# A change to a kernel

A Trainium2 kernel in raw Bass. Each change is traced through the code before it is run; then its result is given, and at the end why.

## The inputs

From the reference program:

~~~python
kernel_name = 'mk_conv_preact_d4_conv_nhwc32_r2_df3bb2'
~~~

The reference program's inputs, by name, type and shape:

~~~text
x: float32 [32, 32, 32, 32]
L0_conv_weight: float32 [1, 32, 32, 32, 32, 9]
L0_conv_bias_p: float32 [1, 32, 32, 32]
L0_conv_gamma: float32 [32]
L0_conv_beta: float32 [32]
L1_conv_weights: float32 [32, 32, 32, 32, 3, 3]
L2_conv_weight: float32 [1, 32, 32, 32, 32, 9]
L2_conv_bias_p: float32 [1, 32, 32, 32]
L2_conv_gamma: float32 [32]
L2_conv_beta: float32 [32]
L3_conv_weight: float32 [32, 32, 560, 32]
L3_conv_idx_a: int32 [496]
L3_conv_idx_b: int32 [496]
~~~

## The kernel

This version passes the check below. Parts that the changes do not touch are left out, as marked.

~~~python
from contextlib import ExitStack
import concourse.bass as bass
from concourse import mybir
F32 = mybir.dt.float32
F16 = mybir.dt.float16
BF16 = mybir.dt.bfloat16
I32 = mybir.dt.int32
ALU = mybir.AluOpType
ACT = mybir.ActivationFunctionType
X = mybir.AxisListType.X
P = 128
B = C = H = W = 32
G = 4
V = 32 // G
TAPS = 3
STATE = V * W * B
BLOCK = W * B
BLOCKS = 8
PIECES = 4
COLS = W // PIECES
CHUNKS = BLOCKS * PIECES
KINDS = 3
REACH = TAPS * C
CHUNK = KINDS * COLS * REACH
PIECE = COLS * B
ABS_DVE = 2048
SLOTS = 8
FIRST_SLOT = (0, 0, 4)
FRONT = 8
PE_SUMS = (((0, 3), (3, 6)), ((0, 4), (4, 8)))
DVE_SQUARES = 5
XSLOTS = 4
GN_COUNT = C * H * 2
BN_COUNT = B * H * W
GN_EPS = 1e-5
BN_EPS = 1e-5
HALF_SCALE = 1024.0
MASKS = 2
PAIRS = W * (W - 1) // 2
FEATS = 2 * W + PAIRS
PT = 4
TILED = PT * P
SQUARES = TILED - PAIRS
C4 = 4
NK = V * C // C4
POS = G * C4
FCOL = POS * B
PART = C * B
KPART = C // C4
GROUP = 4
NGROUP = NK // GROUP
WSLOTS = 4
WSTEP = PT * POS * W
HALF = GROUP // 2
GT = GROUP * PT
GCOLS = GROUP * C4 * B
OWN = G // 2 * C4 * W
STEP = WSTEP + OWN
HCOLS = HALF * C4 * B
ASLOTS = 2
BSLOTS = 4
FSLOTS = 8
LSLOTS = 3
TILES = NK * PT
PILED = 6
PHALF = PART // 2
def build(nc, x, w_conv, bias, gamma_beta, w_pairs, mats, sel_rows, sel_index, split, out):
    ctx = ExitStack()
    with ctx:
        def sb(name, shape, dt):
            return ctx.enter_context(nc.sbuf_tensor(name, shape, dt))
        def sem(name):
            return ctx.enter_context(nc.semaphore(name))
        def sems(name, n):
            return [sem(f"{name}{i}") for i in range(n)]
        state_a = sb("state_a", [P, STATE + BLOCK], F32)
        state_b = sb("state_b", [P, STATE + BLOCK], F32)
        wring = sb("wring", [P, SLOTS, CHUNK], F32)[:, :, :]
        signs = sb("signs", [P, PIECES, CHUNK], F16)[:, :, :]
        near = sb("near", [P, PIECES, PIECE], F32)[:, :, :]
        beyond = sb("beyond", [P, PIECES, PIECE], F32)[:, :, :]
        nothing = sb("nothing", [P, PIECE], F32)[:, :]
        xn_ring = sb("xn_ring", [P, XSLOTS, PIECE], F32)
        bias_sb = [sb(f"bias{m}", [P, BLOCKS * W], F32) for m in range(2)]
        gb_sb = sb("gb_sb", [P, 4], F32)
        mats_sb = sb("mats_sb", [P, 5, P], F32)
        same_half, everywhere, same_channel, same_pair, identity = (mats_sb[:, n, :] for n in range(5))
        stats = sb("stats", [P, 6, 512], F32)
        red = stats[:, 0:2, :]
        mean, rstd, tmp_a, tmp_b = (stats[:, n, :] for n in range(2, 6))
        MB = BLOCKS * B
        sums = stats[:, 0:2, :].rearrange("p s n -> p (s n)")
        sums_sq = state_a[:, STATE:STATE + BLOCK]
        abs_sums = sb("abs_sums", [P, 2 * CHUNKS], F32)
        row_sums = sb("row_sums", [P, BLOCKS * W], F32)
        square_sums = sb("square_sums", [P, 2 * BLOCKS], F32)
        abs_sum = sb("abs_sum", [P, 1], F32)
        sc = sb("sc", [P, 32], F32)
        relu_sums = sb("relu_sums", [P, BLOCKS], F32)
        sel = sb("sel", [P, TILED], F16)
        row_id = sb("row_id", [P, 1], F32)
        unused = sb("unused", [P, CHUNK - ABS_DVE], BF16)
        as_f32 = signs.rearrange("p s n -> p (s n)").bitcast(F32)
        rest = as_f32[:, CHUNK:CHUNK + PIECES * PIECE].rearrange("p (j n) -> p j n", j=PIECES)
        sq_row = as_f32[:, 3 * CHUNK // 2:3 * CHUNK // 2 + BLOCK].rearrange("p (h n) -> p h n", h=2)
        sq_out = stats[:, 0, :]
        sel_i = as_f32[:, 0:TILED].bitcast(I32)
        flat = wring.rearrange("p s n -> p (s n)")
        first = SLOTS // 2 * CHUNK
        wsteps = flat[:, first:first + WSLOTS * STEP].rearrange("p (s n) -> p s n", s=WSLOTS)
        own_x = flat[:, 0:2 * GCOLS].rearrange("p (u n) -> p u n", u=2)
        first = 2 * GCOLS
        parts = flat[:, first:first + 4 * PART].bitcast(F16).rearrange("p (s g n) -> p s g n", s=2, g=G)
        flat16 = signs.rearrange("p s n -> p (s n)")
        hi_lo = flat16[:, 0:4 * PART].rearrange("p (s k n) -> p s k n", s=2, k=2)
        ring = flat16[:, 4 * PART:4 * PART + GROUP * FCOL].rearrange("p (s n) -> p s n", s=GROUP)
        feats = state_b[:, 0:FSLOTS * FCOL].rearrange("p (s n) -> p s n", s=FSLOTS)
        left = state_b[:, FSLOTS * FCOL:(FSLOTS + LSLOTS) * FCOL].rearrange("p (s n) -> p s n", s=LSLOTS)
        BESIDE = (FSLOTS + LSLOTS) * FCOL
        xn = state_b[:, BESIDE:BESIDE + 2 * PART].rearrange("p (s n) -> p s n", s=2)
        psum = ctx.enter_context(nc.psum_tensor("psum", [P, 8, 512], F32))
        x_in = sems("x_in", BLOCKS)
        consts_in = sem("consts_in")
        mats_in = sem("mats_in")
        nothing_set = sem("nothing_set")
        sel_made = sem("sel_made")
        w_in = sems("w_in", SLOTS)
        signs_made = sem("signs_made")
        sums_cleared = sem("sums_cleared")
        abs_made = sem("abs_made")
        conv_done = sem("conv_done")
        piece_begun = sem("piece_begun")
        bank_free = sems("bank_free", 2)
        near_made = sem("near_made")
        beyond_in = sems("beyond_in", PIECES)
        rest_made = sem("rest_made")
        centred = sem("centred")
        xn_made = sem("xn_made")
        hi_made = sem("hi_made")
        front_made = sem("front_made")
        norm_made = sems("norm_made", 3)
        squares = sems("squares", 4)
        gn_red = sems("gn_red", 4)
        piled = sem("piled")
        gn_red_pool = sems("gn_red_pool", 2)
        halved = sem("halved")
        gn_acc = sems("gn_acc", 4)
        gn_sums = sems("gn_sums", 4)
        gn_ready = sems("gn_ready", 4)
        row_squared = sem("row_squared")
        row_summed = sem("row_summed")
        state_done = sems("state_done", 3)
        abs_red = sems("abs_red", 2)
        abs_total = sems("abs_total", 2)
        rows_summed = sem("rows_summed")
        rows_squared = sem("rows_squared")
        bn_sums_in = sems("bn_sums_in", 2)
        bn_sums = sems("bn_sums", 2)
        bn_affine = sems("bn_affine", 2)
        relu_made = sems("relu_made", 2)
        masks_made = sems("masks_made", 2)
        masked = sems("masked", 2)
        relu_red = sems("relu_red", 2)
        relu_total = sems("relu_total", 2)
        inverse = sem("inverse")
        root = sem("root")
# ... lines 167 to 177 left out
        half_in = sem("half_in")
        split_out = sems("split_out", V)
        parts_in = sems("parts_in", V)
        ring_made = sem("ring_made")
        pairs_in = sems("pairs_in", WSLOTS)
        step_begun = sem("step_begun")
        own_copied = sem("own_copied")
# ... lines 185 to 193 left out
        def blk(t, m):
            return t[:, m * BLOCK:(m + 1) * BLOCK]
        def rows_of(t, e):
            return t[:, e * 512:(e + 1) * 512]
        def normed(layer, m, j):
            aux = states[layer][1]
            first = (m + 1) * BLOCK + j * PIECE
            return aux[:, first:first + PIECE]
        def at(e):
            return (e % 2, e // 2) if e < FRONT else divmod(e, PIECES)
        def order(m, j):
            return 2 * j + m if m < 2 else PIECES * m + j
        def needed(n):
            m, j = divmod(n, PIECES)
            return order(min(m + 1, BLOCKS - 1), j)
        def slot(layer, n):
            return (n + FIRST_SLOT[layer]) % (PIECES if layer == 1 else SLOTS)
        def loads(layer, n):
            if layer == 0:
                return n // SLOTS + 1
            if layer == 1:
                return CHUNKS // SLOTS + n // PIECES + 1
            early = CHUNKS // SLOTS + (CHUNKS // PIECES if slot(2, n) < PIECES else 0)
            return early + n // SLOTS + 1
        def wait_normed(eng, layer, e):
            if layer == 1 and e < FRONT:
                eng.wait_ge(front_made, FRONT + e + 1)
            else:
                eng.wait_ge(norm_made[layer], e + 1 - (FRONT if layer == 1 else 0))
# ... lines 223 to 235 left out
        def halves(layer, e):
            m, j = at(e)
            return normed(layer, m, j).bitcast(F16).rearrange("p (k n) -> p k n", k=2)
        @block.sync
        def _(sp):
            def load_weights(layer, n):
                s = slot(layer, n)
                sp.dma_start(wring[:, s, :], w_conv[layer][n]).then_inc(w_in[s], 16)
            def load_pairs(k):
                sp.dma_start(wsteps[:, k % WSLOTS, :], w_pairs[k]).then_inc(pairs_in[k % WSLOTS], 16)
            def signed(n):
                sp.wait_ge(signs_made, n + 1)
                sp.wait_ge(abs_made, n + 1)
            for m in range(BLOCKS):
                sp.dma_start(blk(state_a, m), blk(x, m)).then_inc(x_in[m], 16)
                if m == 1:
                    sp.dma_start(mats_sb[:, :, :], mats).then_inc(mats_in, 16)
# ... lines 253 to 256 left out
            for n in range(CHUNKS):
                if n < PIECES:
                    signed(CHUNKS - SLOTS + n)
                else:
                    sp.wait_ge(conv_done, CHUNKS + n - PIECES + 1)
                load_weights(1, n)
                if n >= CHUNKS // 2 and n % PIECES == 0:
# ... lines 264 to 266 left out
            for n in range(PIECES, CHUNKS):
                if n < SLOTS:
                    sp.wait_ge(conv_done, 2 * CHUNKS - SLOTS + n + 1)
                else:
                    signed(CHUNKS + n - SLOTS)
# ... lines 272 to 276 left out
            def put_split(i):
                sp.wait_ge(hi_split, i + 1)
                sp.wait_ge(lo_split, i + 1)
                sp.dma_start(split[i].rearrange("k p n -> p k n"), hi_lo[:, i % 2, :, :]).then_inc(split_out[i], 16)
            def get_parts(i):
                sp.wait_ge(split_out[i], 16)
                if i >= 2:
                    sp.wait_ge(ring_made, (i - 1) * KPART)
                for side in range(2):
                    for k in range(2):
                        first = (2 * side + k) * W
                        sp.dma_start(parts[first:first + W, i % 2, :, :],
                                     split[i, k].rearrange("(g w) n -> w g n", g=G)).then_inc(parts_in[i], 16)
# ... lines 290 to 304 left out
            for k in range(NK):
# ... lines 306 to 313 left out
                if k % HALF == 1 and k > HALF:
                    done = k // HALF
                    sp.wait_ge(result_made, 2 + done)
                    cols = slice((done - 1) * HALF * C4 * B, done * HALF * C4 * B)
                    sp.dma_start(out[:, cols], state_a[:, cols]).then_inc(out_sem, 16)
            sp.wait_ge(result_made, 2 + 2 * NGROUP)
            cols = slice((2 * NGROUP - 1) * HALF * C4 * B, 2 * NGROUP * HALF * C4 * B)
            sp.dma_start(out[:, cols], state_a[:, cols]).then_inc(out_sem, 16)
            sp.wait_ge(out_sem, 16 * 2 * NGROUP)
        @block.gpsimd
        def _(pool):
# ... lines 325 to 329 left out
            def xn_of(layer, e, made):
                if layer != 1:
                    pool.wait_ge(norm_made[layer], e - XSLOTS + 1)
                sub, mul = normalise(pool, layer, e)
                sub().then_inc(centred, 1)
                centre[0] += 1
                pool.wait_ge(centred, centre[0])
                mul().then_inc(made, 1)
            def low_half(layer, e):
                pool.wait_ge(hi_made, CHUNKS * (layer // 2) + e + 1)
                hv = halves(layer, e)
                pool.tensor_tensor(hv[:, 1, :], xn_ring[:, e % XSLOTS, :], hv[:, 0, :], ALU.subtract).then_inc(norm_made[layer], 1)
            def copy_near(layer, n):
                m, j = divmod(n, PIECES)
                wait_normed(pool, layer, order(m, j))
                if n >= PIECES:
                    pool.wait_ge(conv_done, CHUNKS * layer + n - PIECES + 1)
                dst, src = near[:, j, :], normed(layer, m, j)
                if layer != 1:
                    dst, src = dst.bitcast(F16), src.bitcast(F16)
                pool.tensor_copy(dst, src).then_inc(near_made, 1)
            halvings = [0]
            def sum_squares(layer, m):
                pool.wait_ge(squares[layer], m + 1)
                sq = blk(states[layer][1], m)
                width = BLOCK // 2
                while width > B:
                    pool.tensor_tensor(sq[:, 0:width], sq[:, 0:width], sq[:, width:2 * width], ALU.add).then_inc(halved, 1)
                    halvings[0] += 1
                    pool.wait_ge(halved, halvings[0])
                    width //= 2
                pool.tensor_tensor(red[:, 1, m * B:(m + 1) * B], sq[:, 0:B], sq[:, B:2 * B], ALU.add).then_inc(gn_red_pool[layer], 1)
            for layer in range(3):
                if layer < 2:
# ... lines 364 to 378 left out
            def copy_ring(k):
                if k % (2 * GROUP) == 0 and k < NK:
                    pool.wait_ge(parts_in[k // GROUP // 2] if k else half_in, 16 * 2 * 2)
                if k == GROUP:
                    pool.wait_ge(parts_in[0], 16 * 2 * 2)
                if k >= GROUP:
                    pool.wait_ge(gathered, (k - GROUP + 1) * PT)
                pool.tensor_copy(ring[:, k % GROUP, :].rearrange("p (g n) -> p g n", g=G),
                                 parts[:, k // KPART % 2, :, k % KPART * C4 * B:(k % KPART + 1) * C4 * B]).then_inc(ring_made, 1)
# ... lines 388 to 400 left out
            for i in range(1, PILED):
                pool.wait_ge(squares[3], i + 1)
                if i > 1:
                    pool.wait_ge(piled, i - 1)
                pool.tensor_tensor(blk(state_b, 0), blk(state_b, 0), blk(state_b, i), ALU.add).then_inc(piled, 1)
            m_op, r_op = (t[:, 0:B].unsqueeze(1).to_broadcast([P, C, B]) for t in (mean, rstd))
            def normalise_part(i):
                if i >= 2:
                    pool.wait_ge(squared, 4 * G * (i - 1))
                    pool.wait_ge(hi_split, i - 1)
                    pool.wait_ge(lo_split, i - 1)
                    pool.wait_ge(own_copied, 4 * G * (i - 1))
                dst, src = (t.rearrange("p (c b) -> p c b", b=B) for t in (xn[:, i % 2, :], state_a[:, i * PART:(i + 1) * PART]))
                pool.tensor_tensor(dst, src, m_op, ALU.subtract).then_inc(part_centred, 1)
                pool.wait_ge(part_centred, i)
                pool.tensor_tensor(dst, dst, r_op, ALU.mult).then_inc(part_made, 1)
# ... lines 417 to 419 left out
            for grp in range(NGROUP):
# ... lines 421 to 425 left out
                copy_own(grp, 1)
                if grp % 2 and grp // 2 + 2 < V:
                    normalise_part(grp // 2 + 2)
            copy_ring(NK)
        CONSTS = 16 * 5
        @block.scalar
        def _(act):
            def take_root(out, inv, nth):
                act.wait_ge(inverse, nth)
                act.activation(out, inv, ACT.Sqrt).then_inc(root, 1)
            def square(layer):
                st, aux = states[layer]
                for m in range(BLOCKS):
                    if layer == 0:
                        act.wait_ge(x_in[m], 16)
                    else:
                        act.wait_ge(state_done[0], m + 1)
                    act.activation(blk(aux, m), blk(st, m), ACT.Square).then_inc(squares[layer], 1)
            def sign_of(layer, n):
                done = CHUNKS * (layer // 2) + n
                act.wait_ge(w_in[slot(layer, n)], 16 * loads(layer, n))
                if done:
                    act.wait_ge(signs_made, done)
                act.activation(unused[:, :], wring[:, slot(layer, n), ABS_DVE:], ACT.Abs, accum_out=abs_sums[:, CHUNKS + n:CHUNKS + n + 1])
                act.activation(signs[:, n % PIECES, :], wring[:, slot(layer, n), :], ACT.Sign).then_inc(signs_made, 1)
            def high_half(layer, e):
                if e < FRONT:
                    act.wait_ge(front_made, FRONT * layer + e + 1)
                else:
                    act.wait_ge(xn_made, (CHUNKS - FRONT) * (layer // 2) + e - FRONT + 1)
                act.activation(halves(layer, e)[:, 0, :], xn_ring[:, e % XSLOTS, :], ACT.Copy).then_inc(hi_made, 1)
            def load_beyond(layer, n):
                m, j = divmod(n, PIECES)
                wait_normed(act, layer, needed(n))
                for quad, other in ((0, m + 1), (G - 1, m - 1)):
                    q = slice(quad * C, (quad + 1) * C)
                    src = normed(layer, other, j)[q, :] if 0 <= other < BLOCKS else nothing[q, :]
                    act.dma_start(beyond[q, j, :], src).then_inc(beyond_in[j], 16)
            def used(layer, n):
                if n >= PIECES:
                    act.wait_ge(conv_done, CHUNKS * layer + n - PIECES + 1)
            def square_half(layer, e):
                m = layer // 2
                if e or m:
                    act.wait_ge(rows_squared, 2 * BLOCKS * m + e)
                act.wait_ge(bank_free[e % 2], 1 + BLOCKS * layer + e // 2 + 1)
                act.activation(sq_out, rows_of(states[layer][1], e), ACT.Square,
                               accum_out=square_sums[:, e:e + 1]).then_inc(rows_squared, 1)
            def square_row(e):
                act.wait_ge(bank_free[e % 2], 1 + BLOCKS + e // 2 + 1)
                if e >= 2:
                    act.wait_ge(row_summed, e - 1)
                act.activation(sq_row[:, e % 2, :], rows_of(state_b, e), ACT.Square).then_inc(row_squared, 1)
            act.wait_ge(nothing_set, 1)
            for layer in range(3):
                scratch = states[layer][1]
                if layer < 2:
                    square(layer)
                if layer == 0:
                    act.wait_ge(sums_cleared, 1)
                    act.wait_ge(sel_made, 1)
                if layer == 2:
                    act.wait_ge(conv_done, CHUNKS * 2)
                    act.wait_ge(row_summed, 2 * BLOCKS)
                if layer != 1:
                    for n in range(2):
                        sign_of(layer, n)
                width = MB if layer < 2 else 512
                take_root(rstd[:, 0:width], tmp_a[:, 0:width], (1, 3, 4)[layer])
                if layer == 1:
                    for n in range(CHUNKS):
                        m, j = divmod(n, PIECES)
                        used(1, n)
                        load_beyond(1, n)
                        act.activation(rest[:, j, :].rearrange("p (q h b) -> p q h b", q=2, b=B),
                                       state_a[:, 0:STATE].rearrange("p (q h b) -> p q h b", q=BLOCKS, b=B)
                                       [:, 2 * j:2 * j + 2, PIECES * m:PIECES * (m + 1), :], ACT.Copy).then_inc(rest_made, 1)
                        if n > PIECES and j in (1, 2):
                            square_row(2 * (m - 1) + j - 1)
                    for e in range(2 * BLOCKS - 2, 2 * BLOCKS):
                        square_row(e)
                    continue
                m2 = layer // 2
                ready = 0
                for n in range(CHUNKS):
                    upto = min(CHUNKS, needed(n) + 3)
                    for e in range(ready, upto):
                        high_half(layer, e)
                    ready = max(ready, upto)
                    used(layer, n)
                    load_beyond(layer, n)
                    if n >= 2:
                        sign_of(layer, n)
                    if n > PIECES and n % PIECES in (1, 2):
                        square_half(layer, 2 * (n // PIECES - 1) + n % PIECES - 1)
                for e in range(2 * BLOCKS - 2, 2 * BLOCKS):
                    square_half(layer, e)
                take_root(sc[:, 11:12], sc[:, 15:16], (2, 0, 5)[layer])
                for m in range(BLOCKS):
                    act.wait_ge(bn_affine[m2], m + 1)
                    act.activation(blk(scratch, m), blk(scratch, m), ACT.Relu,
                                   accum_out=relu_sums[:, m:m + 1]).then_inc(relu_made[m2], 1)
                for m in range(MASKS, BLOCKS):
                    act.wait_ge(relu_made[m2], m + 1)
                    act.activation(blk(scratch, m), blk(scratch, m), ACT.Sign).then_inc(masks_made[m2], 1)
            for i in range(V):
                act.wait_ge(transposed, i + 1)
                act.activation(blk(state_b, i), blk(state_a, i), ACT.Square).then_inc(squares[3], 1)
            take_root(rstd[:, 0:B], tmp_a[:, 0:B], 6)
            def high(i):
                act.wait_ge(part_made, i + 1)
                if i >= 2:
                    act.wait_ge(split_out[i - 2], 16)
                act.activation(hi_lo[:, i % 2, 0, :], xn[:, i % 2, :], ACT.Copy, scale=HALF_SCALE).then_inc(hi_split, 1)
            def square_own(grp, half, g):
                act.wait_ge(part_made, grp // 2 + 1)
                if grp:
                    act.wait_ge(own_used, GROUP * (grp - 1) + HALF * (half + 1))
                first = grp % 2 * GCOLS + half * HCOLS
                q = g % 2 * 2 * W + W
                act.activation(own_x[q:q + W, g // 2, half * HCOLS:(half + 1) * HCOLS],
                               xn[g * W:(g + 1) * W, grp // 2 % 2, first:first + HCOLS], ACT.Square).then_inc(squared, 1)
            act.wait_ge(half_made, 1)
            act.activation(hi_lo[:, 0, 0, 0:PHALF], xn[:, 0, 0:PHALF], ACT.Copy, scale=HALF_SCALE).then_inc(hi_half, 1)
            act.wait_ge(part_made, 1)
            act.activation(hi_lo[:, 0, 0, PHALF:PART], xn[:, 0, PHALF:PART], ACT.Copy, scale=HALF_SCALE).then_inc(hi_split, 1)
            for g in range(G):
                square_own(0, 0, g)
# ... lines 554 to 568 left out
        def _(dve):
            chain = [0]
            def link(ins):
                chain[0] += 1
                ins.then_inc(dve_chain, 1)
                dve.wait_ge(dve_chain, chain[0])
            def inverse_root(out, var, tmp, eps, nth):
                link(dve.tensor_scalar(var, var, eps, None, ALU.add))
                dve.reciprocal(tmp, var).then_inc(inverse, 1)
                dve.wait_ge(root, nth)
                link(dve.tensor_tensor(tmp, out, out, ALU.mult))
                link(dve.tensor_tensor(tmp, tmp, var, ALU.mult))
                link(dve.tensor_scalar(tmp, tmp, -0.5, 1.5, ALU.mult, ALU.add))
                link(dve.tensor_tensor(out, out, tmp, ALU.mult))
            dve.memset(sc[:, :], 0.0).then_inc(bank_free[0], 1)
            dve.memset(abs_sums[:, :], 0.0).then_inc(sums_cleared, 1)
            dve.memset(row_sums[:, 0:1], 0.0).then_inc(bank_free[1], 1)
            dve.memset(row_sums[:, 1:2], 0.0).then_inc(result_made, 2)
            dve.wait_ge(consts_in, CONSTS)
            dve.tensor_scalar(sel[:, :], sel_i, row_id[:, 0:1], None, ALU.is_equal).then_inc(sel_made, 1)
            def sum_rows(side, src, m, layer):
                dve.tensor_reduce(red[:, side, m * B:(m + 1) * B], blk(src, m).rearrange("p (h b) -> p b h", b=B), X,
                                  ALU.add).then_inc(gn_red[layer], 1)
            for layer in range(3):
                st, scratch = states[layer]
                if layer < 2:
                    for m in range(DVE_SQUARES):
                        dve.wait_ge(squares[layer], m + 1)
                        sum_rows(1, scratch, m, layer)
                    for m in range(PE_SUMS[layer][-1][1], BLOCKS):
                        dve.wait_ge(x_in[m], 16)
                        sum_rows(0, st, m, layer)
                dve.wait_ge(gn_sums[layer], 1)
                width = MB if layer < 2 else 512
                total, total_sq = psum[:, 4, 0:width], psum[:, 5, 0:width]
                mn, rs, ta, tb = (t[:, 0:width] for t in (mean, rstd, tmp_a, tmp_b))
                link(dve.tensor_scalar(mn, total, 1.0 / GN_COUNT, None, ALU.mult))
                link(dve.tensor_tensor(ta, mn, mn, ALU.mult))
                link(dve.scalar_tensor_tensor(tb, total_sq, 1.0 / GN_COUNT, ta, ALU.mult, ALU.subtract))
                inverse_root(rs, tb, ta, GN_EPS, (1, 3, 4)[layer])
                dve.tensor_scalar(rs, rs, 1.0 if layer == 1 else HALF_SCALE, None, ALU.mult).then_inc(gn_ready[layer], 1)
                dve.wait_ge(gn_ready[layer], 1)
                for e in range(FRONT):
                    if layer != 1 and e >= XSLOTS:
                        dve.wait_ge(norm_made[layer], e - XSLOTS + 1)
                    sub, mul = normalise(dve, layer, e)
                    link(sub())
                    mul().then_inc(front_made, 1)
                if layer == 1:
                    link(dve.memset(sums, 0.0))
                    link(dve.memset(sums_sq, 0.0))
                    for e in range(2 * BLOCKS):
                        m, h = divmod(e, 2)
                        cols = slice(h * 512, (h + 1) * 512)
                        dve.wait_ge(conv_done, CHUNKS + PIECES * m + 3 + h)
                        dve.transpose(rows_of(scratch, e).rearrange("p (w b) -> p w b", b=B),
                                      psum[:, h, :].rearrange("p (w o) -> p w o", o=C)).then_inc(bank_free[h], 1)
                        dve.wait_ge(bank_free[h], 1 + BLOCKS + m + 1)
                        link(dve.tensor_tensor(sums[:, cols], sums[:, cols], rows_of(scratch, e), ALU.add))
                        dve.wait_ge(row_squared, e + 1)
                        dve.tensor_tensor(sums_sq[:, cols], sums_sq[:, cols], sq_row[:, h, :], ALU.add).then_inc(row_summed, 1)
                        dve.wait_ge(row_summed, e + 1)
                    continue
                m2 = layer // 2
                bias_sq = tmp_b[:, 256:512]
                link(dve.tensor_tensor(bias_sq, bias_sb[m2][:, :], bias_sb[m2][:, :], ALU.mult))
                link(dve.tensor_reduce(sc[:, 16:17], bias_sb[m2][:, :], X, ALU.add))
                link(dve.tensor_reduce(sc[:, 17:18], bias_sq, X, ALU.add))
                def evacuate(e):
                    m, h = divmod(e, 2)
                    raw = rows_of(scratch, e).rearrange("p (w b) -> p w b", b=B)
                    dve.wait_ge(conv_done, CHUNKS * layer + PIECES * m + 3 + h)
                    dve.transpose(raw, psum[:, h, :].rearrange("p (w o) -> p w o", o=C)).then_inc(bank_free[h], 1)
                    dve.wait_ge(bank_free[h], 1 + BLOCKS * layer + m + 1)
                    dve.tensor_reduce(row_sums[:, e * 16:(e + 1) * 16], raw, X, ALU.add).then_inc(rows_summed, 1)
                for n in range(CHUNKS):
                    dve.wait_ge(w_in[slot(layer, n)], 16 * loads(layer, n))
                    if n == 0 and m2:
                        dve.wait_ge(abs_red[0], 1)
                    dve.tensor_reduce(abs_sums[:, n:n + 1], wring[:, slot(layer, n), 0:ABS_DVE],
                                      X, ALU.add, apply_absolute_value=True).then_inc(abs_made, 1)
                    if n % PIECES == 3:
                        evacuate(2 * (n // PIECES))
                    if n % PIECES == 0 and n:
                        evacuate(2 * (n // PIECES) - 1)
                evacuate(2 * BLOCKS - 1)
                dve.wait_ge(abs_made, CHUNKS * (m2 + 1))
                dve.wait_ge(signs_made, CHUNKS * (m2 + 1))
                dve.tensor_reduce(abs_sum[:, :], abs_sums[:, :], X, ALU.add).then_inc(abs_red[m2], 1)
                dve.wait_ge(rows_summed, 2 * BLOCKS * (m2 + 1))
                link(dve.tensor_tensor(bias_sq, row_sums[:, :], bias_sb[m2][:, :], ALU.mult))
                link(dve.tensor_reduce(sc[:, 18:19], bias_sq, X, ALU.add))
                link(dve.tensor_reduce(sc[:, 19:20], row_sums[:, :], X, ALU.add))
                dve.wait_ge(rows_squared, 2 * BLOCKS * (m2 + 1))
                link(dve.tensor_reduce(sc[:, 20:21], square_sums[:, :], X, ALU.add))
                link(dve.tensor_scalar(sc[:, 21:22], sc[:, 18:19], 2.0, None, ALU.mult))
                link(dve.tensor_scalar(sc[:, 22:24], sc[:, 16:18], float(B), None, ALU.mult))
                dve.wait_ge(abs_total[m2], 1)
                link(dve.tensor_scalar(sc[:, 0:1], psum[:, 4, 0:1], 1.0 / (P * CHUNKS * CHUNK) / HALF_SCALE, None, ALU.mult))
                link(dve.scalar_tensor_tensor(sc[:, 2:3], sc[:, 19:20], sc[:, 0:1], sc[:, 22:23], ALU.mult, ALU.add))
                link(dve.scalar_tensor_tensor(sc[:, 24:25], sc[:, 20:21], sc[:, 0:1], sc[:, 21:22], ALU.mult, ALU.add))
                dve.scalar_tensor_tensor(sc[:, 3:4], sc[:, 24:25], sc[:, 0:1], sc[:, 23:24], ALU.mult,
                                         ALU.add).then_inc(bn_sums_in[m2], 1)
                dve.wait_ge(bn_sums[m2], 1)
                link(dve.tensor_scalar(sc[:, 6:8], psum[:, 4, 8:10], 1.0 / BN_COUNT, None, ALU.mult))
                link(dve.tensor_tensor(sc[:, 8:9], sc[:, 6:7], sc[:, 6:7], ALU.mult))
                link(dve.tensor_tensor(sc[:, 10:11], sc[:, 7:8], sc[:, 8:9], ALU.subtract))
                inverse_root(sc[:, 11:12], sc[:, 10:11], sc[:, 15:16], BN_EPS, 2 + 3 * m2)
                link(dve.tensor_tensor(sc[:, 4:5], sc[:, 11:12], gb_sb[:, 2 * m2:2 * m2 + 1], ALU.mult))
                link(dve.tensor_tensor(sc[:, 12:13], sc[:, 4:5], sc[:, 6:7], ALU.mult))
                link(dve.tensor_tensor(sc[:, 5:6], gb_sb[:, 2 * m2 + 1:2 * m2 + 2], sc[:, 12:13], ALU.subtract))
                link(dve.tensor_tensor(sc[:, 25:26], sc[:, 4:5], sc[:, 0:1], ALU.mult))
                offset = tmp_b[:, 0:BLOCKS * W]
                link(dve.tensor_scalar(offset, bias_sb[m2][:, :], sc[:, 4:5], sc[:, 5:6], ALU.mult, ALU.add))
                for m in range(BLOCKS):
                    y = blk(scratch, m).rearrange("p (r b) -> p r b", b=B)
                    off = offset[:, m * W:(m + 1) * W].unsqueeze(2).to_broadcast([P, W, B])
                    dve.scalar_tensor_tensor(y, y, sc[:, 25:26], off, ALU.mult, ALU.add).then_inc(bn_affine[m2], 1)
                for m in range(MASKS):
                    dve.wait_ge(relu_made[m2], m + 1)
                    dve.tensor_scalar(blk(scratch, m), blk(scratch, m), 0.0, None, ALU.is_gt).then_inc(masked[m2], 1)
                dve.wait_ge(relu_made[m2], BLOCKS)
                dve.tensor_reduce(sc[:, 13:14], relu_sums[:, :], X, ALU.add).then_inc(relu_red[m2], 1)
                dve.wait_ge(relu_total[m2], 1)
                link(dve.tensor_scalar(sc[:, 14:15], psum[:, 4, 24:25], 1.0 / (BN_COUNT * C), None, ALU.mult))
                for m in range(BLOCKS):
# ... lines 695 to 698 left out
                    dve.scalar_tensor_tensor(blk(st, m), blk(scratch, m), sc[:, 14:15], blk(st, m),
                                             ALU.mult, ALU.add).then_inc(state_done[layer], 1)
                    if layer == 2:
                        dve.wait_ge(state_done[2], m + 1)
# ... lines 703 to 717 left out
            for half in range(2):
                cols = slice(half * PHALF, (half + 1) * PHALF)
                first, old = (t[:, cols].rearrange("p (c b) -> p c b", b=B) for t in (xn[:, 0, :], state_a[:, 0:PART]))
                link(dve.tensor_tensor(first, old, m_op, ALU.subtract))
                dve.tensor_tensor(first, first, r_op, ALU.mult).then_inc((half_made, part_made)[half], 1)
            def low_half_of(half):
                cols = slice(half * PHALF, (half + 1) * PHALF)
                dve.wait_ge((half_made, part_made)[half], 1)
                dve.wait_ge((hi_half, hi_split)[half], 1)
                dve.scalar_tensor_tensor(hi_lo[:, 0, 1, cols], xn[:, 0, cols], HALF_SCALE, hi_lo[:, 0, 0, cols],
                                         ALU.mult, ALU.subtract).then_inc((lo_half, lo_split)[half], 1)
            def low(i):
                dve.wait_ge(part_made, i + 1)
                dve.wait_ge(hi_split, i + 1)
                dve.scalar_tensor_tensor(hi_lo[:, i % 2, 1, :], xn[:, i % 2, :], HALF_SCALE, hi_lo[:, i % 2, 0, :],
                                         ALU.mult, ALU.subtract).then_inc(lo_split, 1)
            def add_result(half):
                dve.wait_ge(mixed, (half + 1) * HALF * PT)
                cols = slice(half * HALF * C4 * B, (half + 1) * HALF * C4 * B)
                dve.tensor_tensor(state_a[:, cols], psum[:, 6 + half % 2, 0:HALF * C4 * B], state_a[:, cols], ALU.add
                                  ).then_inc(result_made, 1)
            low_half_of(0)
            low_half_of(1)
            low(1)
            for n in range(TILES):
                grp, t = n // GT, n % GT
                if t == GT // 2 + 7 and grp % 2 and grp // 2 + 2 < V:
                    low(grp // 2 + 2)
                if n % (HALF * PT) == 3 and n > HALF * PT:
                    add_result(n // (HALF * PT) - 1)
                dve.wait_ge(left_made, n + 1)
                if n >= FSLOTS:
                    dve.wait_ge(mixed, n - FSLOTS + 1)
                dve.tensor_tensor(feats[:, n % FSLOTS, :], psum[:, ASLOTS + n % BSLOTS, :], left[:, n % LSLOTS, :],
                                  ALU.mult).then_inc(feats_made, 1)
            add_result(2 * NGROUP - 1)
        @block.tensor
        def _(pe):
            def conv(layer, it, j, started):
                binary = layer != 1
                pe.wait_ge(near_made, it * PIECES + (CHUNKS * layer + j + 1))
                pe.wait_ge(beyond_in[j], it * 32 + (32 * BLOCKS * layer + 32))
                if j < 2:
                    pe.wait_ge(bank_free[j], it + (BLOCKS * layer + 1))
                if binary:
                    pe.wait_ge(signs_made, it * PIECES + (CHUNKS * (layer // 2) + j + 1))
                    weights, here, there = signs, near.bitcast(F16), beyond.bitcast(F16)
                    here, there = (t.rearrange("p j (k s b) -> p j s k b", k=2, b=B) for t in (here, there))
                else:
                    pe.wait_ge(w_in[j], it * 16 + 16 * loads(1, j))
                    pe.wait_ge(rest_made, it * PIECES + (j + 1))
                    weights, here, there = wring, near, beyond
                    here, there = (t.rearrange("p j (s k b) -> p j s k b", k=1, b=B) for t in (here, there))
                pe.sem_inc(piece_begun, 1)
                weights = weights.rearrange("p n (l s r) -> p n l s r", l=KINDS, s=COLS)
                pairs = [(2, 0, 2, here), (0, 0, 2, here), (1, 2, 2, here), (2, 2, 2, here)]
                singles = [(0, 3, 1, there), (0, 2, 1, here), (1, 1, 1, here), (1, 0, 1, there)]
                for tiles in (pairs, singles):
                    for s in range(COLS):
                        col = j * COLS + s
                        lo, hi = max(col - 1, 0), min(col + 2, W)
                        spans = [(a, b) for a, b in ((lo, min(hi, W // 2)), (max(lo, W // 2), hi)) if a < b]
                        for k in range(2 if binary else 1):
                            for a, b in spans:
                                bank = a // (W // 2)
                                for g, (kind, quad, count, acts) in enumerate(tiles):
                                    q = slice(quad * C, (quad + count) * C)
                                    last = pe.matmul(psum[g * B:(g + 1) * B, bank, (a * C) % 512:(a * C) % 512 + (b - a) * C],
                                                     acts[q, j, s, k, :],
                                                     weights[q, j, kind, s, (a - col + 1) * C:(b - col + 1) * C],
                                                     start=(bank, g) not in started, stop=False, skip_group_check=True)
                                    started.add((bank, g))
                if not binary:
                    views = rest.rearrange("p j (q h b) -> p j q h b", q=2, b=B)
                    for q in range(2):
                        for g in range(G):
                            col = (2 * j + q) * P
                            last = pe.matmul(psum[g * B:(g + 1) * B, col // 512, col % 512:col % 512 + P], views[:, j, q, g, :],
                                             identity, start=False, stop=False, skip_group_check=True)
                last.then_inc(conv_done, 1)
            pe.wait_ge(mats_in, 16)
            for layer in range(3):
                if layer < 2:
                    by_h = state_a[:, 0:STATE].rearrange("p (m h b) -> p h m b", m=BLOCKS, b=B)
                    for first, end in PE_SUMS[layer]:
                        if layer:
                            pe.wait_ge(state_done[0], end)
                        for m in range(first, end) if layer == 0 else ():
                            pe.wait_ge(x_in[m], 16)
                        for h in range(H):
                            pe.matmul(psum[:, 4, first * B:end * B], same_half, by_h[:, h, first:end, :],
                                      start=(first == 0 and h == 0), stop=(h == H - 1), skip_group_check=True)
                    pe.wait_ge(gn_red[layer], DVE_SQUARES + BLOCKS - end)
                    pe.wait_ge(gn_red_pool[layer], BLOCKS - DVE_SQUARES)
                    if end < BLOCKS:
                        pe.matmul(psum[:, 4, end * B:MB], same_half, red[:, 0, end * B:MB], start=False, stop=True,
                                  skip_group_check=True)
                if layer < 2:
                    last = pe.matmul(psum[:, 5, 0:MB], same_half, red[:, 1, 0:MB], start=True, stop=True)
                else:
                    pe.wait_ge(row_summed, 2 * BLOCKS)
                    for side, total in enumerate((sums, sums_sq)):
                        by_t = total.rearrange("p (q t b) -> p q t b", t=2, b=B)
                        for t in range(2):
                            last = pe.matmul(psum[:, 4 + side, :], everywhere, by_t[:, :, t, :], start=(t == 0), stop=(t == 1))
                last.then_inc(gn_sums[layer], 1)
                with pe.Fori(0, BLOCKS) as it:
                    started = set()
                    for j in range(PIECES):
                        conv(layer, it, j, started)
                if layer == 1:
                    continue
                m = layer // 2
                pe.wait_ge(abs_red[m], 1)
                pe.matmul(psum[:, 4, 0:1], everywhere, abs_sum[:, :], start=True, stop=True).then_inc(abs_total[m], 1)
                pe.wait_ge(bn_sums_in[m], 1)
                pe.matmul(psum[:, 4, 8:10], same_channel, sc[:, 2:4], start=True, stop=True).then_inc(bn_sums[m], 1)
                pe.wait_ge(relu_red[m], 1)
                pe.matmul(psum[:, 4, 24:25], everywhere, sc[:, 13:14], start=True, stop=True).then_inc(relu_total[m], 1)
            def squares_of(i):
                for h in range(2):
                    last = pe.matmul(psum[:, 5, :], same_pair, state_b[:, (2 * i + h) * 512:(2 * i + h + 1) * 512],
                                     start=(i == 0 and h == 0), stop=(i == V - 2 and h == 1))
                return last
            for i in range(V):
                pe.wait_ge(transposed, i + 1)
                for h in range(2):
                    last = pe.matmul(psum[:, 4, :], same_pair, state_a[:, (2 * i + h) * 512:(2 * i + h + 1) * 512],
                                     start=(i == 0 and h == 0), stop=(i == V - 1 and h == 1))
                if i == V - 1:
                    last.then_inc(gn_acc[3], 1)
                if i == PILED:
                    pe.wait_ge(piled, PILED - 1)
# ... lines 851 to 854 left out
            pe.wait_ge(gn_red[3], 1)
            pe.matmul(psum[:, 6, 0:B], same_pair, red[:, 1, 0:B], start=True, stop=True).then_inc(gn_sums[3], 1)
            pe.wait_ge(sel_made, 1)
            def gather(j, t):
                if t % PT == 0:
                    pe.wait_ge(ring_made, j * GROUP + (t // PT + 1))
                for side in range(2):
                    half = slice(side * 2 * W, (side + 1) * 2 * W)
                    bank = (0, ASLOTS)[side] + t % (ASLOTS, BSLOTS)[side]
                    last = pe.matmul(psum[:, bank, :], sel[half, t % PT * P:(t % PT + 1) * P],
                                     ring[half, t // PT, :], start=True, stop=True)
                last.then_inc(gathered, 1)
            def own_terms(s):
                w = wsteps[:, s, WSTEP:STEP].rearrange("p (u c o) -> p u c o", u=2, c=C4)
                for c in range(C4):
                    n = s * C4 + c
                    col = (s % HALF * C4 + c) * B
                    for g in range(G):
                        q = slice(g % 2 * 2 * W, (g % 2 + 1) * 2 * W)
                        last = pe.matmul(psum[g * W:(g + 1) * W, 6 + s // HALF, col:col + B], w[q, g // 2, c, :],
                                         own_x[q, g // 2, n * B:(n + 1) * B],
                                         start=(s % HALF == 0 and c == 0), stop=False, skip_group_check=True)
                last.then_inc(own_used, 1)
            def mix(j, t):
                s = t // PT
                pe.wait_ge(feats_made, j * GT + (t + 1))
                wt = wsteps[:, s, 0:WSTEP].rearrange("p (t c g o) -> p t c g o", t=PT, c=C4, g=G)
                f = feats[:, t % FSLOTS, :].rearrange("p (g c b) -> p g c b", g=G, c=C4)
                for c in range(C4):
                    for g in range(G):
                        col = (s % HALF * C4 + c) * B
                        last = pe.matmul(psum[g * W:(g + 1) * W, 6 + s // HALF, col:col + B], wt[:, t % PT, c, g, :],
                                         f[:, g, c, :], start=False, stop=(t % (HALF * PT) == HALF * PT - 1),
                                         skip_group_check=True)
                last.then_inc(mixed, 1)
            def group(j):
                for t in range(GT):
# ... lines 892 to 913 left out
    row = np.zeros((BLOCKS, KINDS, G), int)
    tap = np.zeros((KINDS, G), int)
    for kind, quad, out_row, k in ((0, 0, 1, 0), (0, 1, 1, 1), (0, 2, 1, 2), (0, 3, 0, 0),
                                   (1, 0, 3, 2), (1, 1, 2, 0), (1, 2, 2, 1), (1, 3, 2, 2),
                                   (2, 0, 0, 1), (2, 1, 0, 2), (2, 2, 3, 0), (2, 3, 3, 1)):
        row[:, kind, quad] = PIECES * m + out_row
        tap[kind, quad] = k
    col = np.arange(W)[:, None] + np.arange(TAPS) - 1
    col_tap = np.broadcast_to(TAPS - 1 - np.arange(TAPS), (W, TAPS)).copy()
    col[0, 0], col_tap[0, 0] = 0, 0
# ... lines 924 to 928 left out
def _rearranged(np, inputs):
# ... lines 930 to 937 left out
    gb = np.stack([np.tile(inputs[n], G) for n in
# ... lines 939 to 952 left out
    row = (np.arange(P) % W).astype(np.float32)[:, None]
    return {"x": xs, "w0": w0, "w1": w1, "w2": w2, "b0": b0, "b2": b2, "gb": gb, "pairs3": pairs3,
            "mats": mats, "row": row, "index": index}
def kernel(**inputs):
# ... lines 957 to 962 left out
    a = {k: nc.dram_tensor(f"in_{k}", v.shape, mybir.dt.from_np(v.dtype), kind="ExternalInput").ap()
         for k, v in arrays.items()}
    split = nc.dram_tensor("split", (V, 2, P, PART), F16, kind="Internal").ap()
    out = nc.dram_tensor("out_0", (P, STATE), F32, kind="ExternalOutput").ap()
# ... lines 967 to 972 left out
~~~

## The check

Each version is built for the chip and then run in the instruction-level simulator with its race detector on. The run must end, and the outputs must be finite and agree with the reference within bounds. A version can fail by a data race, a semaphore race, a deadlock, NaN or inf, wrong values, a read of memory that it has not written, or a refusal by the build. The simulator fills memory that was never written with NaN and refuses most reads of bytes that still belong to an earlier tile.

## Change 1, to the kernel above

~~~diff
--- before.py
+++ after.py
@@ -134,6 +134,7 @@
         near_made = sem("near_made")
         beyond_in = sems("beyond_in", PIECES)
         rest_made = sem("rest_made")
+        rest_added = sems("rest_added", 2)
         centred = sem("centred")
         xn_made = sem("xn_made")
         hi_made = sem("hi_made")
@@ -472,7 +473,7 @@
                 act.activation(sq_out, rows_of(states[layer][1], e), ACT.Square,
                                accum_out=square_sums[:, e:e + 1]).then_inc(rows_squared, 1)
             def square_row(e):
-                act.wait_ge(bank_free[e % 2], 1 + BLOCKS + e // 2 + 1)
+                act.wait_ge(rest_added[e % 2], 1 + e // 2 + 1)
                 if e >= 2:
                     act.wait_ge(row_summed, e - 1)
                 act.activation(sq_row[:, e % 2, :], rows_of(state_b, e), ACT.Square).then_inc(row_squared, 1)
@@ -497,6 +498,8 @@
                         m, j = divmod(n, PIECES)
                         used(1, n)
                         load_beyond(1, n)
+                        if n >= PIECES and j % 2 == 0:
+                            act.wait_ge(conv_done, CHUNKS + n - PIECES + 2)
                         act.activation(rest[:, j, :].rearrange("p (q h b) -> p q h b", q=2, b=B),
                                        state_a[:, 0:STATE].rearrange("p (q h b) -> p q h b", q=BLOCKS, b=B)
                                        [:, 2 * j:2 * j + 2, PIECES * m:PIECES * (m + 1), :], ACT.Copy).then_inc(rest_made, 1)
@@ -617,6 +620,8 @@
                 if layer == 1:
                     link(dve.memset(sums, 0.0))
                     link(dve.memset(sums_sq, 0.0))
+                    for h in range(2):
+                        dve.memset(unused[:, h:h + 1], 0.0).then_inc(rest_added[h], 1)
                     for e in range(2 * BLOCKS):
                         m, h = divmod(e, 2)
                         cols = slice(h * 512, (h + 1) * 512)
@@ -624,6 +629,8 @@
                         dve.transpose(rows_of(scratch, e).rearrange("p (w b) -> p w b", b=B),
                                       psum[:, h, :].rearrange("p (w o) -> p w o", o=C)).then_inc(bank_free[h], 1)
                         dve.wait_ge(bank_free[h], 1 + BLOCKS + m + 1)
+                        dve.tensor_tensor(rows_of(scratch, e), psum[:, 2 + h, :], rows_of(scratch, e), ALU.add).then_inc(rest_added[h], 1)
+                        dve.wait_ge(rest_added[h], 1 + m + 1)
                         link(dve.tensor_tensor(sums[:, cols], sums[:, cols], rows_of(scratch, e), ALU.add))
                         dve.wait_ge(row_squared, e + 1)
                         dve.tensor_tensor(sums_sq[:, cols], sums_sq[:, cols], sq_row[:, h, :], ALU.add).then_inc(row_summed, 1)
@@ -788,12 +795,17 @@
                                                      start=(bank, g) not in started, stop=False, skip_group_check=True)
                                     started.add((bank, g))
                 if not binary:
-                    views = rest.rearrange("p j (q h b) -> p j q h b", q=2, b=B)
-                    for q in range(2):
-                        for g in range(G):
-                            col = (2 * j + q) * P
-                            last = pe.matmul(psum[g * B:(g + 1) * B, col // 512, col % 512:col % 512 + P], views[:, j, q, g, :],
-                                             identity, start=False, stop=False, skip_group_check=True)
+                    if j % 2:
+                        half = j // 2
+                        pe.wait_ge(rest_added[half], it + 1)
+                        pe.sem_inc(piece_begun, 1)
+                        rows = rest[:, 2 * half:2 * half + 2, :].rearrange("p j (q h b) -> p (j q) h b", q=2, b=B)
+                        turned = psum[:, 2 + half, :].rearrange("p (q g b) -> p q g b", q=G, b=B)
+                        for quad in range(G):
+                            for h in range(G):
+                                q = slice(quad * C, (quad + 1) * C)
+                                last = pe.matmul(turned[h * C:(h + 1) * C, :, quad, :], identity[q, q], rows[q, :, h, :],
+                                                 start=(quad == 0), stop=(quad == G - 1), skip_group_check=True)
                 last.then_inc(conv_done, 1)
             pe.wait_ge(mats_in, 16)
             for layer in range(3):
~~~

### Trace

Step 1. Inventory of the hunks.
- Adds two semaphores, `rest_added[0..1]`.
- `square_row` waits on `rest_added[e % 2]` instead of `bank_free`.
- ACT's layer 1 loop gains a `conv_done` wait before the `rest` copy for even j from n = 4.
- DVE adds two one-element memsets of `unused`, each incrementing a `rest_added`.
- DVE adds a `tensor_tensor` of PSUM bank 2 + h into `rows_of(scratch, e)`, plus a wait.
- PE replaces the identity matmuls into banks 0/1 on every piece by 16 matmuls into bank 2 + half on odd pieces, with a wait and a second `sem_inc(piece_begun)`.

Step 2. Is the new residual the same number at the same place? Formerly lhsT was `views[:, j, q, g, :]` and rhs the identity, so partition g*32+b, column (2j+q)*128 + quad*32 + c received rest[quad*32+c, j, q, g, b]. The 32x32 `dve.transpose` put this at partition g*32+c, column ((2j+q)*4+quad)*32+b. Now lhsT = `identity[q, q]` (32x32, an identity block) and rhs = `rows[q, :, h, :]`, shape [32, 4, 32]. The output is `turned[h*C:(h+1)*C, :, quad, :]`, partition h*32+c, bank column (jq*4+quad)*32+b. With h = g and jq running 0..3 inside the half, the places agree, and no transpose is needed.

Step 3. Shapes. `rest` has j stride 256 and q stride 128, so `(j q)` merges to a uniform step of 128. `turned` splits 512 as 4x4x32. The `rows` slice and the identity block both start at partition quad*32; the output starts at h*32. N = 128 fits a bank, and fp32 is used on both sides. The DVE add has one PSUM input and one SBUF input, fp32 output to SBUF: legal, since the Trainium skill's PSUM page allows one PSUM tensor input.

Step 4. Accumulate bits. For each h, `start=(quad == 0)` clears bank x quadrant h and writes the quad 0 columns (jq*128 + 0..31). Quads 1 to 3 write other columns with start False, where the bits are clear, so they overwrite. The skill's PSUM page says a strided output sets bits only on its own columns. Every one of the 512 columns is written before DVE reads. The next block clears again. In banks 0/1 the convolution's own `started` logic is untouched and still covers each (bank, g).

Step 5. Does any row-tile overlap matter? Matmuls from row groups 0, 32, 64, 96 hit one bank back to back; the PSUM page warns that two row tiles writing one bank x quadrant at once collide. Here (quad 0, h 0) and (quad 1, h 0) are three matmuls apart, and the skill gives about 4 ns between tile starts, so on silicon they might overlap. The convolution's pairs and singles already send different row groups to the same bank x quadrant, for instance g = 0 takes quads 0-1 and then quad 3. The ordering between PE instructions is program order, with PSUM writes landing in issue order by the same page. This remains a residual risk, not a demonstrated failure of the check.

Step 6. Banks 2 and 3, PE against DVE. `rest_added[h]` is 1 after the memset and m+2 after block m's add. PE at block `it` waits for `it + 1`: block 0 needs 1, block 3 needs 4 (block 2's add), block 7 needs 8 (block 6's add). WAR closed. For RAW, row h = 0 waits `conv_done` >= 32+4m+3, past piece 1 (32+4m+2); row h = 1 waits 32+4m+4, exactly piece 3, whose `last` is the final identity matmul. Even pieces leave `last` on the convolution's final matmul, so the counter still rises by one per piece.

Step 7. `rest` reuse. Piece 0's rows are now read at piece 1. For n = 4 ACT waits `conv_done` >= 32+4-4+2 = 34, piece 1 of block 0; for n = 6 it waits 36, piece 3; for n = 30 it waits 60, piece 3 of block 6. Odd j uses `used(1, n)`: n = 5 waits 34 and n = 7 waits 36, which cover their readers. PE piece 1 waits `rest_made` >= 4it+2 and piece 3 waits 4it+4, both covering the pair. Closed.

Step 8. Do the stronger waits form a cycle? ACT n = 6 needs piece 3 of block 0: `beyond_in[3]` from n = 3, `rest_made` 4 and `rest_added[1]` >= 1, all earlier. At n = 5, `square_row(0)` needs `rest_added[0]` >= 2, hence `conv_done` 35, piece 2 of block 0, already fed. Middle trip, n = 16: needs piece 1 of block 3. PE there needs `rest_added[0]` >= 4 (add of e = 4) and `bank_free[1]` >= 12 (transpose of e = 5). DVE reaches e = 5 after `row_squared` >= 5, that is `square_row(4)`, issued at n = 13. n = 18 needs piece 3 of block 3, so the add of e = 5, which also needs only square 4. Last: after n = 31, `square_row(14)` needs piece 2 of block 7, and `square_row(15)` needs piece 3, whose copies were all issued. There is no cycle.

Step 9. Semaphore order. Could a `rest_added` increment race with a wait? Add e = 0 comes after `conv_done` 35, and PE's wait for 1 precedes that. The next increment of `rest_added[0]`, at e = 2, follows `row_squared` >= 2, so ACT's wait for 2 has passed, and follows `conv_done` 39, so PE's wait for 2 has passed. The same holds for index 1. All increments come from DVE in FIFO order. The semaphore total stays below the 256 on the core, of which some are reserved.

Step 10. The memset target. ACT writes `unused` in `sign_of` for layers 0 and 2. DVE waited `signs_made` >= 32 before `abs_red`, and the Sign follows the Abs on ACT's FIFO. In layer 2 ACT writes only after its own `rest_added` waits >= 2, which follow the memsets. Nobody reads these values.

Step 11. The in-place add. DVE waits `bank_free[h]` for its transpose before adding, waits `rest_added[h]` >= m+2 before `sums`, and ACT squares only after that same value. So both statistics see the complete state. The overwritten normed region is the one the transpose already overwrote under the same `conv_done` wait. `row_summed` 16, which layer 2 waits for, follows the last add.

Step 12. The extra `piece_begun` increment: no printed line waits on it; a wait in left-out lines is not visible. Banks 2 and 3 have no other printed user before the tail's `gather`, far behind layer 2.

Step 13. Weighing. Layout, bits, buffer reuse, counts and the ordering of waits all close. The riskiest new access is PE's write to bank 2 + half against DVE's read, closed by `pe.wait_ge(rest_added[half], it + 1)`. The forecast is a pass, with small doubt from row-tile writes into one bank and the unseen lines.

Verdict before the run: it passes the check (chance of passing: 88 in 100).

### Result

The version failed with a data race.

~~~text
PsumBankConflict: PSUM bank conflict (core 0): PE WRITE(psum) and the earlier PE WRITE(psum) both use PSUM bank 2, partitions 0-31, and nothing orders them: the earlier instruction is PE instruction #4623 and engine PE is only synchronized with PE instructions through #4486. PSUM collision: two Tensor Engine matmuls from different row tiles (stationary operands at SBUF partitions 0 and 32, tiling mode 32x32) write the same PSUM bank quadrant (partitions 0-31 and 0-31) without ordering. The PE array runs different row tiles of one tiling mode concurrently; on trn2 this is NRT error 1004 (PSUM_COLLISION) at 4 or more fp32 columns per matmul and silently wrong sums at 1-2 columns.
Prior Instruction I-6690 :  PE Matmult out=[dt.float32@psum_set+1024:[[4096, 32], [128, 4], [1, 32]]] in=[dt.float32@signs_set+2304:[[4608, 32], [128, 4], [1, 32]], dt.float32@mats_sb_set+512:[[640, 32], [1, 32]]] start_tensor_calc=True stop_tensor_calc=False tile_size=(32, 32) tile_position=(0, 0) 
Current Instruction I-6694 :  PE Matmult out=[dt.float32@psum_set+1056:[[4096, 32], [128, 4], [1, 32]]] in=[dt.float32@signs_set+149760:[[4608, 32], [128, 4], [1, 32]], dt.float32@mats_sb_set+21024:[[640, 32], [1, 32]]] start_tensor_calc=False stop_tensor_calc=False tile_size=(32, 32) tile_position=(32, 0) 
~~~

## Trying a fix

Step 5 found this: I-6690 (`tile_position=(0, 0)`) and I-6694 (`tile_position=(32, 0)`) are quad 0 and quad 1 at h = 0, in bank 2. Program order does not order row tiles of one tiling mode that write one bank quadrant. `identity[q, q]` causes it; contracting all 128 partitions with `identity[:, q]` leaves one row tile.

~~~diff
--- before.py
+++ after.py
@@ -805,5 +805,5 @@
                             for h in range(G):
                                 q = slice(quad * C, (quad + 1) * C)
-                                last = pe.matmul(turned[h * C:(h + 1) * C, :, quad, :], identity[q, q], rows[q, :, h, :],
+                                last = pe.matmul(turned[h * C:(h + 1) * C, :, quad, :], identity[:, q], rows[:, :, h, :],
                                                  start=(quad == 0), stop=(quad == G - 1), skip_group_check=True)
                 last.then_inc(conv_done, 1)
~~~

Column block `identity[:, q]` selects the same 32 rows of `rest`, and the other 96 add zeros, so values, columns and start flags stay. Every residual matmul now spans 128 rows and 32 columns, like the original identity matmuls, so no two row tiles share bank 2 or 3. Each matmul now reads all partitions, which the `rest_made` waits already cover. The small doubt is a later fault that the first stop hid. Chance of passing: 90 in 100.

The patched version passed the check.

The run confirms that no unordered row-tile writes remain, and that the values hold with `identity[:, q]` and `rows[:, :, h, :]`; the patched version was not run on a chip. The patch cures the fault: the conflicting row tiles are gone, with no wait added. It gives up the 32-row contraction, and with it the overlap of row tiles. A completion wait between the `quad` rounds would be another way to order the writes; it was not run.

## Why change 1 failed

The PSUM page gives the rule, and the message repeats it: different row tiles of one tiling mode may not write one bank quadrant at the same time, and software must order them; disjoint columns do not help. Before the change, each residual matmul contracted all partitions; in the convolution each `g` meets one row tile in `pairs` (64 rows) and one in `singles` (32 rows). At 128 columns per matmul, page and message give error 1004.

The trace in hindsight. Step 5 had the cause in hand and wrongly set it aside as a residual risk, relying on program order and on the convolution as precedent.

Start and completion order does not keep two streams out of the bank in the same cycle. The step's own 4 ns start spacing puts the pair, four starts apart, about 16 ns apart, against at least 53 ns for 128 columns at 2.4 GHz, so overlap was to be expected.

The precedent was not checked for tiling mode: g = 0 uses `(2, 0, 2, here)`, 64 rows, then `(0, 3, 1, there)`, 32 rows, whereas the new loop has four row tiles in one 32x32 mode. "Three matmuls apart" is also loose: three stand between, and the second is the fourth after.

Step 13 then named PE's write against DVE's read as the riskiest access. The riskiest was PE against PE. The patched version keeps the bank, the columns and the accumulate flags of the change, so the layout that the trace checked in steps 2 to 4 was not at fault.

To carry over. When a full-height matmul is split into row tiles, list for each PSUM bank and 32-partition quadrant which row tiles of one tiling mode write it. Two of them that no wait on completion, directly or through another engine, and no explicit drain orders can collide, whatever columns they use and although the queue issues them in order.
